# A change to a kernel

A Trainium2 kernel in raw Bass. Each change is traced through the code before it is run; then its result is given, and at the end why.

## The inputs

From the reference program:

~~~python
kernel_name = 'mk_xattn_ffn_d1_seqx_r2_a7a5c8'
~~~

The reference program's inputs, by name, type and shape:

~~~text
x: float32 [2, 2048, 512]
ctx_1024: float32 [2, 154, 512]
L0_xattn_Wq: float32 [512, 512]
L0_xattn_bq: float32 [512]
L0_xattn_Wk: float32 [512, 512]
L0_xattn_bk: float32 [512]
L0_xattn_Wv: float32 [512, 512]
L0_xattn_bv: float32 [512]
L0_xattn_Wo: float32 [512, 512]
L0_xattn_bo: float32 [512]
L0_ffn_wqkv: float32 [2, 512, 1536]
L0_ffn_q_scale: float32 [2, 64]
L0_ffn_k_scale: float32 [2, 64]
L0_ffn_wo: float32 [2, 512, 512]
L0_ffn_ln_g: float32 [2, 512]
L0_ffn_ln_b: float32 [2, 512]
L0_ffn_w1: float32 [2, 512, 2730]
L0_ffn_b1: float32 [2, 2730]
L0_ffn_w2: float32 [2, 1365, 512]
L0_ffn_b2: float32 [2, 512]
~~~

## The kernel

This version passes the check below. Parts that the changes do not touch are left out, as marked.

~~~python
from contextlib import ExitStack
import numpy as np
import concourse.bass as bass
from concourse import mybir
F32 = mybir.dt.float32
F32R = mybir.dt.float32r
ACT = mybir.ActivationFunctionType
ALU = mybir.AluOpType
AX = mybir.AxisListType
P = 128
B, N, D = 2, 2048, 512
T = B * N
DC = D // P
# ... lines 14 to 28 left out
NI = NT // 4
# ... lines 30 to 44 left out
        self.before = l * self.count
# ... lines 46 to 137 left out
def cross_sems(sem):
    s = {f"ld_{x}": [sem(f"x_ld_{x}{half}") for half in range(2)] for x in "kv"}
    for n in ("dv_own", "dv_ve", "pl_rs", "dv_xn", "pe_x", "ac_x", "dv_x", "pe_q", "ac_q", "dv_q", "ctx_out"):
# ... lines 141 to 156 left out
def context_phase(nc, io, ps, ident, sem, dram, neg_half, zero_row, consts_done,
# ... lines 158 to 166 left out
    with ExitStack() as st:
# ... lines 168 to 195 left out
        with nc.Block() as block:
# ... lines 197 to 245 left out
            def _(e):
# ... lines 247 to 271 left out
                e.wait_ge(keep["dv_x"], DC)
# ... lines 273 to 280 left out
                        e.wait_ge(w_ld[n % w.slots], w.landed(n))
                        e.activation(w.hi(n), w.staged(n), ACT.Copy).then_inc(w_hi, 1)
                for c in range(DC):
                    e.wait_ge(pe_t, c + 1)
                    e.activation(cT[0][:, c, :], ps[:, c, 0:BSC], ACT.Copy).then_inc(ac_t, 1)
                round_weights(0, VALUES_W)
                e.wait_ge(ld_small, 48)
                for c in range(DC):
                    e.wait_ge(pe_k, c + 1)
                    e.activation(kT[0][:, c, :], ps[:, 4 + c, 0:BSC], ACT.Identity, bias=bk[:, c:c + 1]).then_inc(ac_k, 1)
                for k in range(DC):
                    e.wait_ge(keep["pe_x"], k + 1)
                    e.activation(xT[0][:, k, :], ps[:, 4 + k, :], ACT.Copy).then_inc(keep["ac_x"], 1)
                keys_in_place(e, 0)
                round_weights(VALUES_W, QUERIES_W)
                for t in range(TT):
                    e.wait_ge(dv_vf, t + 1)
                    e.activation(v[0][:, t, :], v_full[:, t, :], ACT.Copy).then_inc(ac_v, 1)
                    round_weights(QUERIES_W + t, QUERIES_W + t + 1)
                e.wait_ge(keep["pe_q"], 1)
                e.activation(qT[0][:, 0, :], ps[:, TURNS, :], ACT.Identity, bias=bq[:, 0:1]).then_inc(keep["ac_q"], 1)
            @block.vector
            def _(e):
                def rest_of_weights(n0, n1):
                    for n in range(n0, n1):
                        e.wait_ge(w_hi, w.done(n + 1))
                        e.tensor_tensor(w.lo(n), w.staged(n), w.hi(n).bitcast(F32), ALU.subtract).then_inc(w_lo, 1)
                for c in range(DC):
                    e.wait_ge(ac_t, c + 1)
                    e.tensor_tensor(cT[1][:, c, :], ps[:, c, 0:BSC], cT[0][:, c, :].bitcast(F32), ALU.subtract).then_inc(dv_t, 1)
                rest_of_weights(0, KEYS_W)
                e.wait_ge(keep["ld_x"][0], 16)
                for tt in range(GT):
                    ins = e.bn_stats(stats[:, tt, :], x_in[:, 0, tt, :])
                ins.then_inc(keep["dv_own"], 1)
                e.wait_ge(keep["dv_own"], 1)
                for tt in range(GT):
                    e.bn_aggr(mv[:, tt, :], stats[:, tt, :]).then_inc(keep["dv_own"], 1)
                e.wait_ge(keep["dv_own"], 1 + GT)
                e.tensor_scalar(ve[:].rearrange("p (t o) -> p t o", o=1), mv[:, :, 1:2], EPS, None, ALU.add).then_inc(keep["dv_ve"], 1)
                rest_of_weights(KEYS_W, VALUES_W)
                e.wait_ge(keep["pl_rs"], 1)
                for tt in range(GT):
                    e.tensor_scalar(xn[:, tt, :], x_in[:, 0, tt, :], mv[:, tt, 0:1], rs[:, tt:tt + 1],
                                    ALU.subtract, ALU.mult).then_inc(keep["dv_xn"], 1)
                e.wait_ge(ld_small, 48)
                for c in range(DC):
                    e.wait_ge(ac_k, c + 1)
                    e.scalar_tensor_tensor(out=kT[1][:, c, :], in0=ps[:, 4 + c, 0:BSC], scalar=bk[:, c:c + 1],
                                           in1=kT[0][:, c, :].bitcast(F32), op0=ALU.add, op1=ALU.subtract).then_inc(dv_k, 1)
                for k in range(DC):
                    e.wait_ge(keep["ac_x"], k + 1)
                    e.tensor_tensor(xT[1][:, k, :], ps[:, 4 + k, :], xT[0][:, k, :].bitcast(F32), ALU.subtract).then_inc(keep["dv_x"], 1)
                rest_of_weights(VALUES_W, QUERIES_W)
                for t in range(TT + 1):
                    if t < TT:
                        e.wait_ge(pe_v, t + 1)
                        e.tensor_tensor(v_full[:, t, :], ps[0:SCH, t, :], bv[:], ALU.add).then_inc(dv_vf, 1)
                    if t:
                        e.wait_ge(ac_v, t)
                        e.tensor_tensor(v[1][:, t - 1, :], v_full[:, t - 1, :], v[0][:, t - 1, :].bitcast(F32), ALU.subtract).then_inc(dv_v, 1)
                        rest_of_weights(QUERIES_W + t - 1, QUERIES_W + t)
                e.wait_ge(keep["ac_q"], 1)
                e.scalar_tensor_tensor(out=qT[1][:, 0, :], in0=ps[:, TURNS, :], scalar=bq[:, 0:1],
                                       in1=qT[0][:, 0, :].bitcast(F32), op0=ALU.add, op1=ALU.subtract).then_inc(keep["dv_q"], 1)
def cross_phase(nc, io, ps, ident, sem, neg_half, dram, keep, y, ahead):
    ld_small = sem("x_small")
    ld_k, ld_v, dv_own, dv_ve, pl_rs, dv_xn, pe_x, ac_x, dv_x, pe_q, ac_q, dv_q = (keep[n] for n in (
        "ld_k", "ld_v", "dv_own", "dv_ve", "pl_rs", "dv_xn", "pe_x", "ac_x", "dv_x", "pe_q", "ac_q", "dv_q"))
    st_x1, st_y, pl_xb = sem("x_st_x1"), dram["st_y"], sem("x_pl_xb")
    pe_s, dv_max, ac_exp, dv_rc, pl_p = sem("x_pe_s"), sem("x_dv_max"), sem("x_ac_exp"), sem("x_dv_rc"), sem("x_pl_p")
    pe_t, ac_t, dv_t = sem("x_pe_t"), sem("x_ac_t"), sem("x_dv_t")
    pe_o, ac_o, dv_o = sem("x_pe_o"), sem("x_ac_o"), sem("x_dv_o")
    pe_w, dv_x1, dv_y = sem("x_pe_w"), sem("x_dv_x1"), sem("x_dv_y")
    dv_vy, pl_ry = sem("x_dv_vy"), sem("x_pl_ry")
    NS = DC * GT
    NM = DC * QK
    SCALE = float(XD) ** -0.5
    rows_of = [min(P, QW - k * P) for k in range(QK)]
    K_LOADED, V_LOADED = 16 * 2 * QUAD, 16 * 2 * len(SEGMENTS)
# ... lines 361 to 367 stand in the diff
        return next((QK * q + k, X_SLOT[q, k] if x else None) for q in range(DC) for k in range(QK) for x in range(2)
                    if (not x or (q, k) in X_SLOT) and turn(q, k, x) == n)
    wq, wo, k_bd, v_bd, x_in, ld_x = (keep[name] for name in ("wq", "wo", "k_bd", "v_bd", "x_in", "ld_x"))
    with ExitStack() as st:
        def sb(name, shape, dt=F32):
            return st.enter_context(nc.sbuf_tensor(name, shape, dt))
        xT, qT, bq, stats, mv, ve, rs = (keep[n] for n in ("xT", "qT", "bq", "stats", "mv", "ve", "rs"))
        bo = sb("bo_rows", [P, D])
        xn = sb("xn", [P, GT, D])
        stats_y = sb("y_stats", [P, GT, 6])
        mv_y = sb("y_mv", [P, GT, 2])
        ve_y = sb("y_ve", [P, GT])
        rs_y = sb("y_rs", [P, GT])
        mx = sb("x_mx", [P, NS, QUAD])
        nmx = sb("x_nmx", [P, NS, QUAD])
        sm = sb("x_sm", [P, NS, QUAD])
        rc = sb("x_rc", [P, NS, QUAD])
        prob = sb("x_prob", [P, 2, GT, QW])
        pT = [sb(f"xpT_{x}", [P, QK, G], F32R) for x in "hl"]
        oT = [sb(f"xoT_{x}", [P, DC, G], F32R) for x in "hl"]
        class Group:
            def __init__(self, it, before, turn):
                self.it, self.before, self.turn = it, before, turn
                self.first, self.last = it == 0, it == NG - 1
            def slot(self, off):
                return (self.before + off) % XSLOTS
            def round(self, off):
                return self.turn + (self.before + off) // XSLOTS
            def row(self, e, off, late=0):
                return (self.it + off) * G + late
        def run(e, body):
            body(Group(0, 0, 0), None)
            for turn in range((NG - 2) // XSLOTS):
                for s in range(XSLOTS):
                    body(Group(turn * XSLOTS + (1 + s), 1 + s, turn), s)
            body(Group(NG - 1, NG - 1, 0), None)
        with nc.Block() as block:
            @block.sync
            def _(e):
                def rows(ap, r):
                    return ap[bass.ds(r, G), :].rearrange("(t p) d -> p t d", p=P)
                e.dma_start(bo[:], io["bo"].to_broadcast([P, D])).then_inc(ld_small, 16)
                def store_before(g, it):
                    r, r_late = g.row(e, -1), g.row(e, -1, 1)
                    e.wait_ge(dv_x1, GT * it)
                    e.dma_start(rows(dram["x1"], r), x_in[:, g.slot(-1)]).then_inc(st_x1, 16)
                    e.wait_ge(dv_y, GT * it)
                    if it + 2 < NG:
                        e.wait_ge(st_x1, 16 * it)
                        e.dma_start(x_in[:, g.slot(2)], rows(io["x"], (it + 2) * G)).then_inc(ld_x[g.slot(2)], 16)
                    e.dma_start(rows(dram["y"], r), y[:]).then_inc(st_y, 16)
                    late = rows(dram["late"], r_late)
                    if not ends_sequence(it * G):
                        e.dma_start(late, y[:, :, HALF:D]).then_inc(st_y, 16)
                    else:
                        e.dma_start(late[:, 0:GT - 1], y[:, 0:GT - 1, HALF:D]).then_inc(st_y, 16)
                        e.dma_start(late[0:P - 1, GT - 1], y[0:P - 1, GT - 1, HALF:D]).then_inc(st_y, 16)
                def body(g, s):
                    if g.first:
                        return
                    if g.it == SECOND - 1:
                        e.wait_ge(pe_s, NS * g.it + GT * K_HALVES[0][1])
                        load_keys(e, keep, dram, 1, 0)
                    store_before(g, g.it)
                    if g.it == SECOND - 1:
                        e.wait_ge(pe_s, NS * g.it + GT * K_HALVES[1][1])
                        load_keys(e, keep, dram, 1, 1)
                        for half, (_, c1) in enumerate(V_HALVES):
                            e.wait_ge(pe_o, DC * g.it + c1)
                            load_values(e, keep, dram, 1, half)
                load_values(e, keep, dram, 0, 0)
                run(e, body)
                e.wait_ge(st_x1, 16 * (NG - 2))
                e.wait_ge(st_y, 32 * (NG - 3) + 16)
                for t in range(3):
                    load_tile(e, ahead["s"], ahead["h_in"], ahead["dram"], t)
                e.wait_ge(st_x1, 16 * (NG - 1))
                for n in range(ahead["pieces"]):
                    load_piece(e, ahead["s"], ahead["w"], n)
                store_before(Group(NG, NG, 0), NG)
                e.wait_ge(st_x1, 16 * NG)
            @block.gpsimd
            def _(e):
# ... lines 451 to 464 left out
                def body(g, s):
                    for q in range(DC):
                        for k in range(GT):
# ... lines 468 to 471 left out
                            if q == 0 and k == 0 and not (g.first or g.last):
                                root(g.it + 1)
                            if q == 1 and k == 1 and not g.first:
                                root_y(g.it - 1)
                root(1)
                for k in range(GT):
                    divide(0, 0, k)
                e.wait_ge(ld_small, 16)
                for k in range(GT):
                    add_bias(0, 0, k)
                run(e, body)
                root_y(NG - 1)
            @block.tensor
            def _(e):
                def transpose_x(it, k, bank):
                    e.wait_ge(dv_xn, GT * it + GT)
                    for tt in range(GT):
                        last = e.transpose(ps[:, bank, tt * P:(tt + 1) * P], xn[:, tt, k * P:(k + 1) * P], ident[:])
                    last.then_inc(pe_x, 1)
                def bank_of_turn(it, n, last_group):
                    if last_group:
                        e.wait_ge(dv_t, max(NM * it + n - 1, 0))
                    elif n < 2:
                        e.wait_ge(dv_t, max(NM * it + n - 1, 0))
                    else:
                        m, c = in_turn(n - 2)
                        if c is None:
                            e.wait_ge(dv_t, NM * it + m + 1)
                        else:
                            e.wait_ge(dv_x, DC * (it + 1) + c + 1)
                    return 4 + n % 2
                def queries(c, free):
                    free()
                    for k in range(DC):
                        last = split_matmul(e, ps[:, TURNS, :], [x[:, k, c * P:(c + 1) * P] for x in wq],
                                            [x[:, k, :] for x in xT], k == 0, k == DC - 1)
                    last.then_inc(pe_q, 1)
                def scores(it, c, tt):
                    n = GT * c + tt
                    if tt == 0:
                        e.wait_ge(dv_q, DC * it + (c + 1))
                    e.wait_ge(ac_exp, max(NS * it + (n - 1), 0))
                    for pair in range(2):
                        r = slice(64 * pair, 64 * pair + 64)
                        last = split_matmul(e, ps[:, 2 * (n % 2) + pair, 0:2 * SC],
                                            [x[r, c % DC, tt * P:(tt + 1) * P] for x in qT],
                                            [x[r, c % DC, :, :].rearrange("p a s -> p (a s)") for x in k_bd], True, True)
                    last.then_inc(pe_s, 1)
                def transpose_p(it, m, last_group):
                    c, k = divmod(m, QK)
                    if k == 0:
                        e.wait_ge(pl_p, NS * it + GT * (c + 1))
                    bank = bank_of_turn(it, m if last_group else turn(c, k, 0), last_group)
                    for tt in range(GT):
                        last = e.transpose(ps[0:rows_of[k], bank, tt * P:(tt + 1) * P],
                                           prob[:, c % 2, tt, k * P:k * P + rows_of[k]], ident[:])
                    last.then_inc(pe_t, 1)
                def values(it, m):
                    c, k = divmod(m, QK)
                    if k == 0:
                        e.wait_ge(dv_o, DC * it + c)
                    e.wait_ge(dv_t, NM * it + (m + 1))
                    last = split_matmul(e, ps[:, V_BANK, :], [x[0:rows_of[k], c % DC, k, :] for x in v_bd],
                                        [x[0:rows_of[k], k, :] for x in pT], k == 0, k == QK - 1)
                    if k == QK - 1:
                        last.then_inc(pe_o, 1)
                def project(tt, bank, free):
                    free()
                    for c in range(DC):
                        last = split_matmul(e, ps[:, bank, :], [x[:, c, tt * P:(tt + 1) * P] for x in oT],
                                            [x[:, c, :] for x in wo], c == 0, c == DC - 1)
                    last.then_inc(pe_w, 1)
                def body(g, s):
                    it = g.it
                    def q_out(n):
                        return lambda: e.wait_ge(dv_q, DC * it + n)
                    def w_out(n):
                        return lambda: e.wait_ge(dv_x1, GT * it + (n - GT))
                    def reloaded(half, loaded):
                        if it == SECOND:
                            e.wait_ge(half, loaded)
# ... lines 553 to 558 stand in the diff
                                    scores(it, q + 1, 3)
                            transpose_p(it, m, g.last)
                            if (q, k) in X_SLOT and not g.last:
                                transpose_x(it + 1, X_SLOT[q, k], bank_of_turn(it, turn(q, k, 1), False))
                            if (q, k) == (0, 1):
# ... lines 564 to 576 stand in the diff
                            elif k >= 2:
                                if k == 2 and q in (0, DC - 1):
                                    reloaded(ld_v[q // (DC - 1)], V_LOADED if q else 2 * V_LOADED)
                                values(it, m - 2)
                            if k == GT and not (g.last and q >= DC - 2):
                                if (q, it) == (DC - 2, SECOND - 1):
                                    e.wait_ge(ld_k[0], K_LOADED)
                                if q == 0:
                                    reloaded(ld_k[1], K_LOADED)
                                scores(it, q + 2, 0)
                            if (q, k) == (0, 2) and not g.first:
                                e.wait_ge(dv_o, DC * it)
                                project(0, TURNS, q_out(3))
                            elif (q, k) in ((0, 3), (0, 4)) and not g.first:
                                project(k - 2, TURNS, w_out(k - 2))
                def nothing():
                    pass
                scores(0, 0, 0)
                scores(0, 0, 1)
                queries(1, nothing)
                scores(0, 0, 2)
                scores(0, 0, 3)
                scores(0, 1, 0)
                e.wait_ge(ld_v[0], V_LOADED)
                run(e, body)
                values(NG, -2)
                values(NG, -1)
                e.wait_ge(dv_o, DC * NG)
                for tt in range(GT):
                    project(tt, tt, nothing)
            @block.scalar
            def _(e):
                def hi_x(it, k, bank):
                    e.wait_ge(pe_x, DC * it + k + 1)
                    e.activation(xT[0][:, k, :], ps[:, bank, :], ACT.Copy).then_inc(ac_x, 1)
                def hi_q(it, c):
                    e.wait_ge(pe_q, DC * it + (c + 1))
                    e.activation(qT[0][:, c % DC, :], ps[:, TURNS, :], ACT.Identity, bias=bq[:, c % DC:c % DC + 1]).then_inc(ac_q, 1)
                def exps(it, c, tt):
                    n = (GT * c + tt) % NS
                    e.wait_ge(dv_max, NS * it + (GT * c + tt + 1))
                    for r in range(QUAD):
                        ins = e.activation(prob[:, c % 2, tt, r * SC:(r + 1) * SC],
                                           ps[:, 2 * (n % 2) + r // 2, (r % 2) * SC:(r % 2 + 1) * SC], ACT.Exp,
                                           bias=nmx[:, n, r:r + 1], scale=SCALE, accum_out=sm[:, n, r:r + 1])
                    ins.then_inc(ac_exp, 1)
                def hi_p(it, m, bank):
                    k = m % QK
                    e.wait_ge(pe_t, NM * it + m + 1)
                    e.activation(pT[0][0:rows_of[k], k, :], ps[0:rows_of[k], bank, :], ACT.Copy).then_inc(ac_t, 1)
                def hi_o(it, c):
                    e.wait_ge(pe_o, DC * it + (c + 1))
                    e.activation(oT[0][:, c % DC, :], ps[:, V_BANK, :], ACT.Copy).then_inc(ac_o, 1)
                def body(g, s):
                    it = g.it
                    for q in range(DC):
                        more = not (g.last and q == DC - 1)
                        for k in range(QK):
                            if k == 1 and not (g.first and q == 0):
                                hi_o(it, q - 1)
                            if k == (2 if q == 0 else 3) and (q < 2 or not g.last):
                                hi_q(it, q + 2)
                            hi_p(it, QK * q + k, 4 + (QK * q + k if g.last else turn(q, k, 0)) % 2)
                            if (q, k) in X_SLOT and not g.last:
                                hi_x(it + 1, X_SLOT[q, k], 4 + turn(q, k, 1) % 2)
                            if k in (0, 2, 3) and more:
                                exps(it, q + 1, max(k, 1))
                            if k == GT and not (g.last and q >= DC - 2):
                                exps(it, q + 2, 0)
                exps(0, 0, 0)
                exps(0, 0, 1)
                hi_q(0, 1)
                exps(0, 0, 2)
                exps(0, 0, 3)
                exps(0, 1, 0)
                run(e, body)
                hi_o(NG, -1)
            @block.vector
            def _(e):
                own = [0, 0]
                def mark(ins):
                    ins.then_inc(dv_own, 1)
                    own[0] += 1
                def settle():
                    e.wait_ge(dv_own, own[1] + own[0])
                def moments(slot, times, tiles):
                    if 0 in tiles:
                        e.wait_ge(ld_x[slot], times * 16 + 16)
                    for tt in tiles:
                        ins = e.bn_stats(stats[:, tt, :], x_in[:, slot, tt, :])
                    if GT - 1 in tiles:
                        mark(ins)
                        settle()
                        for tt in range(GT):
                            mark(e.bn_aggr(mv[:, tt, :], stats[:, tt, :]))
                        settle()
                        e.tensor_scalar(ve[:].rearrange("p (t o) -> p t o", o=1), mv[:, :, 1:2], EPS, None, ALU.add).then_inc(dv_ve, 1)
                def normalise(it, slot, tiles):
                    e.wait_ge(pl_rs, it + 1)
                    for tt in tiles:
                        e.tensor_scalar(xn[:, tt, :], x_in[:, slot, tt, :], mv[:, tt, 0:1], rs[:, tt:tt + 1],
                                        ALU.subtract, ALU.mult).then_inc(dv_xn, 1)
                def lo_x(it, k, bank):
                    e.wait_ge(ac_x, DC * it + k + 1)
                    e.tensor_tensor(xT[1][:, k, :], ps[:, bank, :], xT[0][:, k, :].bitcast(F32), ALU.subtract).then_inc(dv_x, 1)
                def lo_q(it, c):
                    e.wait_ge(ac_q, DC * it + (c + 1))
                    e.scalar_tensor_tensor(out=qT[1][:, c % DC, :], in0=ps[:, TURNS, :], scalar=bq[:, c % DC:c % DC + 1],
                                           in1=qT[0][:, c % DC, :].bitcast(F32), op0=ALU.add, op1=ALU.subtract).then_inc(dv_q, 1)
                def maxima(it, c, tt):
                    n = (GT * c + tt) % NS
                    e.wait_ge(pe_s, NS * it + (GT * c + tt + 1))
                    b0 = 2 * (n % 2)
                    mark(e.tensor_reduce(mx[:, n, :].rearrange("p (a r) -> p a r", a=2),
                                         ps[:, b0:b0 + 2, 0:2 * SC].rearrange("p a (r s) -> p a r s", r=2), AX.X, ALU.max))
                    settle()
                    e.tensor_scalar(nmx[:, n, :], mx[:, n, :], -SCALE, None, ALU.mult).then_inc(dv_max, 1)
                def recip(it, c, tt):
                    n = (GT * c + tt) % NS
                    e.wait_ge(ac_exp, NS * it + (GT * c + tt + 1))
                    e.reciprocal(rc[:, n, :], sm[:, n, :]).then_inc(dv_rc, 1)
                def lo_p(it, m, bank):
                    k = m % QK
                    e.wait_ge(ac_t, NM * it + m + 1)
                    e.tensor_tensor(pT[1][0:rows_of[k], k, :], ps[0:rows_of[k], bank, :],
                                    pT[0][0:rows_of[k], k, :].bitcast(F32), ALU.subtract).then_inc(dv_t, 1)
                def lo_o(it, c):
                    e.wait_ge(ac_o, DC * it + (c + 1))
                    e.tensor_tensor(oT[1][:, c % DC, :], ps[:, V_BANK, :], oT[0][:, c % DC, :].bitcast(F32), ALU.subtract).then_inc(dv_o, 1)
                def add_x1(it, slot, tt, bank):
                    if tt == 0:
                        e.wait_ge(pl_xb, GT * it + GT)
                    e.wait_ge(pe_w, GT * it + (tt + 1))
                    e.tensor_tensor(x_in[:, slot, tt, :], ps[:, bank, :], x_in[:, slot, tt, :], ALU.add).then_inc(dv_x1, 1)
                def moments_y(it, slot, tt):
                    e.wait_ge(dv_x1, GT * it + (tt + 1))
                    mark(e.bn_stats(stats_y[:, tt, :], x_in[:, slot, tt, :]))
                    settle()
                    mark(e.bn_aggr(mv_y[:, tt, :], stats_y[:, tt, :]))
                    if tt == GT - 1:
                        settle()
                        e.tensor_scalar(ve_y[:].rearrange("p (t o) -> p t o", o=1), mv_y[:, :, 1:2], EPS, None, ALU.add).then_inc(dv_vy, 1)
                def finish(it, slot, tt):
                    if tt == 0:
                        e.wait_ge(pl_ry, it + 1)
                        e.wait_ge(st_y, 32 * it + (16 if it * G >= N else 0))
                    e.tensor_scalar(y[:, tt, :], x_in[:, slot, tt, :], mv_y[:, tt, 0:1], rs_y[:, tt:tt + 1],
                                    ALU.subtract, ALU.mult).then_inc(dv_y, 1)
                def body(g, s):
                    it, old = g.it, not g.first
                    own[0], own[1] = 0, OWN_BEFORE if g.first else OWN * it + (OWN_BEFORE + OWN_FIRST - OWN) - (LEAD if g.last else 0)
                    for q in range(DC):
                        more = not (g.last and q == DC - 1)
                        for k in range(QK):
                            x1_of = {(0, 3): 0, (0, 4): 1, (1, 0): 2, (1, 1): 3}.get((q, k))
                            if x1_of is not None and old:
                                add_x1(it - 1, g.slot(-1), x1_of, TURNS)
                            if k == (2 if q == 0 else 3) and (q < 2 or not g.last):
                                lo_q(it, q + 2)
                            if k in (0, 2) and more:
                                maxima(it, q + 1, max(k, 1))
                            if k == 1 and (q or old):
                                lo_o(it, q - 1)
                            if k in (0, 1, 3, 4) and more:
                                recip(it, q + 1, (0, 1, None, 2, 3)[k])
                            lo_p(it, QK * q + k, 4 + (QK * q + k if g.last else turn(q, k, 0)) % 2)
                            if (q, k) in X_SLOT and not g.last:
                                lo_x(it + 1, X_SLOT[q, k], 4 + turn(q, k, 1) % 2)
                            if k == 2 and more:
                                maxima(it, q + 1, 3)
                            if k == GT and not (g.last and q >= DC - 2):
                                maxima(it, q + 2, 0)
                            if (q, k) in ((0, 1), (0, 2)) and not g.last:
                                normalise(it + 1, g.slot(1), (0, 1) if k == 1 else (2, 3))
                            if x1_of is not None and old:
                                moments_y(it - 1, g.slot(-1), x1_of)
                            if (q, k) in ((1, 2), (2, 2)) and old:
                                for tt in ((0, 1) if q == 1 else (2, 3)):
                                    finish(it - 1, g.slot(-1), tt)
                            if (q, k) in ((DC - 1, 2), (DC - 1, 4)) and it + 2 < NG:
                                moments(g.slot(2), g.round(2), (0, 1) if k == 2 else (2, 3))
                    assert it + 2 >= NG or own[0] == (OWN_FIRST if g.first else OWN), own[0]
                own[0] = LEAD
                maxima(0, 0, 0)
                maxima(0, 0, 1)
                moments(1, 0, range(GT))
                recip(0, 0, 0)
                lo_q(0, 1)
                maxima(0, 0, 2)
                recip(0, 0, 1)
                maxima(0, 0, 3)
                recip(0, 0, 2)
                recip(0, 0, 3)
                maxima(0, 1, 0)
                assert own[0] == OWN_BEFORE
                run(e, body)
                lo_o(NG, -1)
                slot = (NG - 1) % XSLOTS
                for tt in range(GT):
                    add_x1(NG - 1, slot, tt, tt)
                    moments_y(NG - 1, slot, tt)
                for tt in range(GT):
                    finish(NG - 1, slot, tt)
def attention_sems(sem):
    s = {n: [sem(f"a_{n}{u}") for u in range(4)] for n in ("ld_h", "ld_rot", "ld_y", "st")}
    for n in ("ld_small", "k_copy", "dv_own", "pe_h", "ac_h", "dv_h", "pe_qkv", "ac_sq", "dv_ssq", "pl_rn", "dv_norm",
              "pl_tab", "pl_m1", "pl_m2", "pl_rot", "ac_v", "dv_v", "pe_r", "ac_r", "dv_r", "pe_s", "dv_s", "ac_exp", "dv_rc", "dv_p",
              "pe_t", "ac_t", "dv_t", "pe_o", "ac_o", "dv_o", "pe_w", "dv_y"):
        s[n] = sem(f"a_{n}")
    s["w_ld"], s["w_hi"], s["w_lo"] = [sem(f"w_attn_ld{k}") for k in range(SLOTS["w_attn"])], sem("w_attn_hi"), sem("w_attn_lo")
    return s
def attention_pieces(io, stage, l):
    def weight(name):
        src = io[name].rearrange("l k n -> (l k) n")
        return [src[bass.ds(l * D + k * P, P), :] for k in range(DC)]
    return Pieces(stage.rearrange("p (s d) -> p s d", d=D), SLOTS["w_attn"],
                  [a[:, j * D:(j + 1) * D] for j in range(3) for a in weight("wqkv")] + weight("wo"), l)
def load_tile(e, s, h_in, dram, t):
    e.dma_start(h_in[:, t % 4, 0:HALF], dram["src"][bass.ds(t * P, P), 0:HALF]).then_inc(s["ld_h"][t % 4], 16)
    e.dma_start(h_in[:, t % 4, HALF:D], dram["src_late"][bass.ds(t * P, P), :]).then_inc(s["ld_h"][t % 4], 16)
def attention_phase(nc, io, ps, ident, s, neg_half, l, h_in, y_in, w, dram, ahead):
    LH = NT * HEADS
    with ExitStack() as st:
        def sb(name, shape, dt=F32):
            return st.enter_context(nc.sbuf_tensor(f"{name}{l}", shape, dt))
        wqkv = [sb(f"wqkv_{x}", [P, DC, 3 * D], F32R) for x in "hl"]
        wo = [sb(f"wo_{x}", [P, DC, D], F32R) for x in "hl"]
        hT = [sb(f"hT_{x}", [P, DC, P], F32R) for x in "hl"]
        qT = [sb(f"qT_{x}", [P, 2, DC, P], F32R) for x in "hl"]
        kT = [sb(f"kT_{x}", [P, DC, 6, P], F32R) for x in "hl"]
        v = [sb(f"v_{x}", [P, 4, D], F32R) for x in "hl"]
        pT = [sb(f"pT_{x}", [P, 4, KEYS], F32R) for x in "hl"]
        oT = [sb(f"oT_{x}", [P, DC, P], F32R) for x in "hl"]
        rot = sb("rot", [P, 4, 4, DH])
        qk_scale = sb("qk_scale", [P, 4, DH])
        sq = sb("sq", [P, 2, D])
        ssq = sb("ssq", [P, 2, HEADS])
        rn = sb("rn", [P, 2, HEADS])
        qk = sb("qk", [P, 2, D])
        m1 = sb("m1", [P, 2, D])
        m2 = sb("m2", [P, 2, D])
# ... lines 818 to 850 left out
        with nc.Block() as block:
# ... lines 852 to 956 left out
            def _(e):
# ... lines 958 to 1044 left out
                for t in range(NT):
                    for p in range(4):
# ... lines 1047 to 1054 left out
                        elif p == 1:
                            transpose_h(t + 2)
                            output(t - 1)
                        elif p == 2:
# ... lines 1059 to 1066 left out
            def _(e):
# ... lines 1068 to 1131 left out
                for t in range(NT):
                    for p in range(4):
                        if p == 0:
                            hi_o(t - 1, 1)
                        elif p == 2:
# ... lines 1137 to 1143 left out
                        elif p == 1:
                            hi_h(t + 2)
                        elif p == 2:
# ... lines 1147 to 1152 left out
            def _(e):
# ... lines 1154 to 1241 left out
                for t in range(NT):
                    for p in range(4):
                        if p == 0:
                            norms(t + 1, 1)
                        elif p == 2:
                            residual(t - 1)
                        elif p == 3:
# ... lines 1249 to 1253 left out
                        elif p == 1:
                            lo_v(t + 1)
                        elif p == 2:
# ... lines 1257 to 1265 left out
                        elif p == 1:
                            lo_h(t + 2)
                        elif p == 2:
# ... lines 1269 to 1277 left out
def ffn_sems(sem):
    s = {n: sem(f"f_{n}") for n in (
        "ld_small", "ld_in", "ld_res", "st", "dv_own", "dv_ve", "pl_rs", "dv_z", "pe_x", "ac_x", "dv_xh", "dv_x",
# ... lines 1281 to 1296 left out
    before = l * (32 * NG + 16)
# ... lines 1298 to 1328 left out
def ffn_phase(nc, io, ps, ident, s, l, t_in, res, w, dram, ahead):
# ... lines 1330 to 1336 left out
    with ExitStack() as st:
# ... lines 1338 to 1373 left out
        with nc.Block() as block:
# ... lines 1375 to 1450 left out
            def _(e):
                def transpose_x(g, k, behind):
# ... lines 1453 to 1455 left out
                    elif behind is not None:
# ... lines 1457 to 1460 left out
                def hidden(g, m):
# ... lines 1462 to 1464 left out
                    for x in range(2):
# ... lines 1466 to 1468 left out
                        for k in range(DC):
                            if m == 0 and x == 0:
                                e.wait_ge(s["dv_x"], at(DC, g, k + 1))
# ... lines 1472 to 1511 left out
            def _(e):
# ... lines 1513 to 1519 left out
                def affine(g, k):
                    e.wait_ge(s["pe_x"], at(DC, g, k + 1))
                    e.wait_ge(s["dv_x"], at(DC, g, k - 1))
# ... lines 1523 to 1546 left out
            def _(e):
# ... lines 1548 to 1553 left out
                def split_x(g, k):
# ... lines 1555 to 1557 left out
                    e.tensor_tensor(xT[1][:, k, :], x_full[:, k % 2, :], xT[0][:, k, :].bitcast(F32), ALU.subtract).then_inc(s["dv_x"], 1)
# ... lines 1559 to 1602 left out
def window_masks():
    q, k = np.arange(P)[:, None], np.arange(KEYS)[None, :] - 2 * P
    mask = np.where((k <= q) & (q <= k + WIN), np.float32(0), np.float32(MASKED)).astype(np.float32)
    first = np.repeat(mask[None, None, :, 0:2 * P], NI, 0).repeat(2, 1)
    for i in range(0, NI, NI // B):
        first[i, 0] = MASKED
        first[i, 1, :, 0:P] = MASKED
    return mask, np.ascontiguousarray(first.reshape(NI * 2 * P, 2 * P))
# ... lines 1611 to 1639 left out
~~~

## The check

Each version is built for the chip and then run in the instruction-level simulator with its race detector on. The run must end, and the outputs must be finite and agree with the reference within bounds. A version can fail by a data race, a semaphore race, a deadlock, NaN or inf, wrong values, a read of memory that it has not written, or a refusal by the build. The simulator fills memory that was never written with NaN and refuses most reads of bytes that still belong to an earlier tile.

## Change 1, to the kernel above

~~~diff
--- before.py
+++ after.py
@@ -361,7 +361,7 @@
     LEAD = 1 + GT
     OWN_BEFORE, OWN_FIRST, OWN = 2 * LEAD + GT + 1, LEAD + NS, LEAD + NS + 2 * GT
     SECOND = N // G
-    X_SLOT = {(1, 3): 0, (1, 4): 1, (2, 0): 2, (2, 1): 3}
+    X_SLOT = {(1, 2): 0, (1, 3): 1, (1, 4): 2, (2, 0): 3}
     def turn(q, k, x):
         return QK * q + k + sum((a, b) < (q, k) for a, b in X_SLOT) + x
     def in_turn(n):
@@ -553,6 +553,13 @@
                     for q in range(DC):
                         for k in range(QK):
                             m = QK * q + k
+                            if (q, k) == (1, 2):
+                                queries(3, q_out(3) if g.first else w_out(4))
+                            elif (q, k) == (2, 2) and not g.last:
+                                e.wait_ge(dv_x, DC * it + 2 * DC)
+                                queries(0, q_out(4))
+                            elif (q, k) == (3, 2) and not g.last:
+                                queries(1, q_out(5))
                             if k in (0, 2) and not (g.last and q == DC - 1):
                                 scores(it, q + 1, k + 1 if k == 0 else k)
                                 if k == 2:
@@ -564,13 +571,6 @@
                                 queries(2, q_out(2))
                             elif (q, k) == (1, 0) and not g.first:
                                 project(3, TURNS, w_out(3))
-                            elif (q, k) == (1, 2):
-                                queries(3, q_out(3) if g.first else w_out(4))
-                            elif (q, k) == (2, 2) and not g.last:
-                                e.wait_ge(dv_x, DC * it + 2 * DC)
-                                queries(0, q_out(4))
-                            elif (q, k) == (3, 2) and not g.last:
-                                queries(1, q_out(5))
                             if k == 0 and not (g.first and q == 0):
                                 values(it, m - 2)
                                 values(it, m - 1)
~~~

### Trace

1. The diff, in order.
   - X_SLOT: the four next-group transposes move from (1,3),(1,4),(2,0),(2,1) to (1,2),(1,3),(1,4),(2,0). This shifts `turn`, `in_turn`, banks 4 and 5, pe_x/ac_x/dv_x and xT.
   - Added block: queries(3), queries(0) and queries(1) now head their k == 2 step, before `scores`.
   - Removed block: the same three calls, which followed `transpose_p`/`transpose_x`. They touch bank TURNS, xT, wq, pe_q.

2. Sizes from the code: DC = GT = 4, QK = 5, NM = 20, NS = 16. Turns are 0..6 for m = 0..6, then:
   - 7 = m7, 8 = x0
   - 9 = m8, 10 = x1
   - 11 = m9, 12 = x2
   - 13 = m10, 14 = x3
   - 15 = m11, and on to 23 = m19.

   There are still 24 turns, so parity is kept across groups. The next group's n = 0 waits dv_t 20·it−1, which is m18 (turn 22, bank 4). n = 1 waits 20·it, which is m19 (turn 23, bank 5). The last group takes its bank from m and waits the same sums. Closed.

3. Is each reused transpose bank free?
   - Turn 8 (bank 4) waits turn 6: dv_t 20it+7.
   - Turn 9 waits turn 7: dv_t 20it+8.
   - Turn 10 waits x0: `e.wait_ge(dv_x, DC * (it + 1) + c + 1)` = 4it+5.
   - Turn 15 waits turn 13, m10.
   - Turn 16 waits x3: 4it+8.

   Each DVE read follows its ACT read through ac_t or ac_x, so both readers are done. ACT and DVE compute banks from the same `turn(q, k, 1)`. Closed.

4. Can x0 at (1,2) overwrite xT while queries(3) still reads this group's xT? With the slot alone moved and the call left behind it, yes. The added block issues queries(3) first, then scores, transpose_p(7), transpose_x(it+1, 0). `hi_x` waits pe_x 4(it+1)+1, raised by that later transpose. The Trainium skill's TensorE page says matmuls start and complete in program order, so queries(3) has finished reading both halves. `lo_x` follows through ac_x. Closed by `e.wait_ge(pe_x, DC * it + k + 1)`.

5. Is xn ready? `transpose_x` waits dv_xn 4(it+1)+4. For it = 0 that is 8: four from the context phase and four from `normalise(1, ...)` at (0,1) and (0,2). Those DVE steps do not need PE's (1,2). The root for it+1 is called at Pool's (0,0). Its inner lines are left out, but this call still precedes the new use. The next overwrite of xn, in the next body, follows `lo_x` on DVE and so the transposes. Closed.

6. TURNS before queries(3). First group: q_out(3), dv_q ≥ 3, raised by lo_q(0,2) at (0,2) from queries(2) at (0,1). Other groups: w_out(4), dv_x1 ≥ 4it, the fourth add_x1 at DVE's (1,1), fed by project(3) at PE's (1,0). Neither needs scores from (1,2), which are now behind the wait. Closed.

7. queries(0) at (2,2) waits dv_x 4it+8. The last increment is lo_x(it+1,3) at DVE's (2,0), from x3 at PE's (2,0). In front of it on DVE stand maxima(it,3,1) and recip(it,3,0); their scores were issued at (2,0) and (1,4). Its q_out(4) is 4it+4, from lo_q(it,3) at (1,3). queries(1) at (3,2) waits 4it+5, from lo_q(it,4) at (2,3), fed by queries(0). No wait refers to PE work behind it.

8. Circular wait inside (1,2)? PE: queries(3); scores(it,2,2) needs ac_exp 16it+9, scores(it,2,3) needs 16it+10, which is exps(it,2,1) at ACT's (1,0). Then turns 7 and 8. ACT: hi_p, hi_x, exps(it,2,2). DVE: maxima(2,2), recip(2,1), lo_p, lo_x, maxima(2,3). Every entry depends on work already issued. At (1,3) turn 10 needs lo_x of (1,2), also earlier. The last group skips x transposes and, through `not g.last`, the last two queries. Closed.

9. qT after the reorder. hi_q(it,3) writes column 3 while scores(it,2,2..3) read column 2. hi_q(it,4) writes 0 against reads of 3. hi_q(it,5) writes 1 against reads of 0. Previous readers of each written column precede its queries call on PE. pe_q is still raised in the order 2, 3, 0, 1, matching hi_q's counts. Closed.

10. Side effects: `values` sits in a separate `if k == 0` chain, so removing the elif arms leaves it alone. pT, V_BANK, oT and the dv_own totals are unchanged, since `lo_x` marks nothing. All four x transposes use distinct c, so arithmetic is the same.

11. No fault was found. The riskiest new access is hi_x writing xT[0][:, 0, :] at (1,2), closed by the pe_x wait with queries(3) ahead of the transpose on PE. The forecast is a pass.

Verdict before the run: it passes the check (chance of passing: 95 in 100).

### Result

The version passed the check.

## Why change 1 passed

A near version failed with a data race:

~~~text
RaceCondition: Single-core race (core 0)
WRITE(xT_h) without proper synchronization with prior op READ(xT_h) which is PE instruction #290, but this WRITE is only synchronized with PE instructions through #287.
Prior Instruction I-1148 :  PE Matmult out=[dt.float32@banks_set+3584:[[4096, 128], [1, 512]]] in=[dt.float32r@xT_h_set:[[2048, 128], [1, 512]], dt.float32r@wq_l_set+384:[[2048, 128], [1, 128]]] start_tensor_calc=False stop_tensor_calc=False tile_size=(128, 128) tile_position=(0, 0) 
[cut]
~~~

From that version to this one:

~~~diff
--- before.py
+++ after.py
@@ -554,4 +554,11 @@
                         for k in range(QK):
                             m = QK * q + k
+                            if (q, k) == (1, 2):
+                                queries(3, q_out(3) if g.first else w_out(4))
+                            elif (q, k) == (2, 2) and not g.last:
+                                e.wait_ge(dv_x, DC * it + 2 * DC)
+                                queries(0, q_out(4))
+                            elif (q, k) == (3, 2) and not g.last:
+                                queries(1, q_out(5))
                             if k in (0, 2) and not (g.last and q == DC - 1):
                                 scores(it, q + 1, k + 1 if k == 0 else k)
@@ -565,11 +572,4 @@
                             elif (q, k) == (1, 0) and not g.first:
                                 project(3, TURNS, w_out(3))
-                            elif (q, k) == (1, 2):
-                                queries(3, q_out(3) if g.first else w_out(4))
-                            elif (q, k) == (2, 1) and not g.last:
-                                e.wait_ge(dv_x, DC * it + 2 * DC)
-                                queries(0, q_out(4))
-                            elif (q, k) == (3, 1) and not g.last:
-                                queries(1, q_out(5))
                             if k == 0 and not (g.first and q == 0):
                                 values(it, m - 2)
@@ -635,5 +635,5 @@
                             if k == 1 and not (g.first and q == 0):
                                 hi_o(it, q - 1)
-                            if k == (3 if q == 1 else 2) and (q < 2 or not g.last):
+                            if k == (2 if q == 0 else 3) and (q < 2 or not g.last):
                                 hi_q(it, q + 2)
                             hi_p(it, QK * q + k, 4 + (QK * q + k if g.last else turn(q, k, 0)) % 2)
@@ -732,5 +732,5 @@
                             if x1_of is not None and old:
                                 add_x1(it - 1, g.slot(-1), x1_of, TURNS)
-                            if k == (3 if q == 1 else 2) and (q < 2 or not g.last):
+                            if k == (2 if q == 0 else 3) and (q < 2 or not g.last):
                                 lo_q(it, q + 2)
                             if k in (0, 2) and more:
~~~

The fragile place is (q, k) = (1, 2). `X_SLOT` now puts `transpose_x(it + 1, 0, ...)` there, and its `pe_x` increment lets `hi_x` write `xT[0][:, 0, :]`, while `queries(3)` of the same step still needs the current group's xT. The guard on that write is `e.wait_ge(pe_x, DC * it + k + 1)`, which covers only PE work up to the transpose. The new version calls `queries(3, ...)` at the head of the step, so its reads precede that transpose on PE. The TensorE page says matmuls start and complete in program order, so the same wait covers them.

The near version called `queries(3)` behind `transpose_x`. Its message names a PE matmul reading `xT_h_set` at offset 0 and `wq_l_set+384`, writing `banks_set+3584`. 384 = 3·128 gives c = 3 with k = 0, and 3584 = 7·512 fits bank 7; this is `queries(3)`. The write is synchronised only through PE #287, while the read is #290. The writer is not named in the printed part; likely it is `hi_x` for column 0. The deciding rule is code order plus that PE completion rule, and the message confirms the gap.

On a chip. No chip run of this version is shown, and a pass in the simulator leaves that open.

The trace in hindsight. The forecast was right. Step 4 decided it: it named the overwrite, said that leaving the call behind the transpose would break, and closed it with the `pe_x` wait. The near run confirms that hazard. One detail in step 8 is false: "recip(2,1)" is listed for (1,2), but `if k in (0, 1, 3, 4) and more` skips k = 2; recip(it, 2, 1) runs at (1,1), so the no-cycle conclusion stands. The turns and the waits 20it+7, 20it+8, 4it+5 and 4it+8 recount correctly. Step 5 places the root for it+1 at Pool's (0,0), which is false for the first group: `not (g.first or g.last)` skips it there, and `root(1)` runs before `run(e, body)`, so it still precedes the new use. Step 5 rested partly on left-out Pool lines; the pass settles that doubt for the simulator.

To carry over. When a transpose whose semaphore releases an overwrite of a shared operand moves earlier, check that every PE read of the old contents is issued before that transpose, since the writer's wait covers PE work only up to it.
